# A change to a kernel

A Trainium2 kernel in raw Bass. Each change is traced through the code before it is run; then its result is given, and at the end why.

## The inputs

From the reference program:

~~~python
kernel_name = 'mk_hybrid_d1_jaxref_r8_b0eea7'
~~~

The reference program's inputs, by name, type and shape:

~~~text
L0_attn_a_x: float32 [4, 1024, 128]
L0_attn_a_Wv: float32 [128, 256]
L0_attn_a_bv: float32 [256]
L0_attn_a_Wg: float32 [128, 256]
L0_attn_a_bg: float32 [256]
L0_attn_a_Win: float32 [128, 128]
L0_attn_a_bin_: float32 [128]
L0_attn_a_Wout: float32 [256, 128]
L0_attn_a_bout: float32 [128]
L0_attn_a_g_qq: float32 [128]
L0_attn_a_b_qq: float32 [128]
L0_attn_a_g_qk: float32 [128]
L0_attn_a_b_qk: float32 [128]
L0_attn_a_g_lq: float32 [128]
L0_attn_a_b_lq: float32 [128]
L0_attn_a_g_lk: float32 [128]
L0_attn_a_b_lk: float32 [128]
L0_attn_b_q_w: float32 [16, 64, 128]
L0_attn_b_q_b: float32 [16, 1, 64]
L0_attn_b_k_w: float32 [16, 64, 128]
L0_attn_b_k_b: float32 [16, 1, 64]
L0_attn_b_v_w: float32 [16, 64, 128]
L0_attn_b_v_b: float32 [16, 1, 64]
L0_attn_b_l_w: float32 [128, 1024]
L0_attn_b_l_b: float32 [1, 128]
L0_ffn_Wr: float32 [128, 8]
L0_ffn_W1: float32 [8, 128, 512]
L0_ffn_b1: float32 [8, 512]
L0_ffn_W2: float32 [8, 512, 128]
L0_ffn_b2: float32 [8, 128]
~~~

## The kernel

This version passes the check below. Parts that the changes do not touch are left out, as marked.

~~~python
from contextlib import ExitStack
import concourse.bass as bass
from concourse import mybir
F32 = mybir.dt.float32
F32R = mybir.dt.float32r
BF16 = mybir.dt.bfloat16
U32 = mybir.dt.uint32
I32 = mybir.dt.int32
ALU = mybir.AluOpType
ACT = mybir.ActivationFunctionType
X_AXIS = mybir.AxisListType.X
P = 128
B = 4
S = 1024
T = S // P
HALF = 512
GROUP = 32
INNER = 256
EH = INNER // P
E = 8
CAP = int(S / E * 1.25)
HID = 512
HC = HID // P
SLOTS = E * CAP
ST = SLOTS // P
HEADS = 16
HD = 64
PAIRS = HEADS // 2
EPS = 1e-5
SKIPPED = float(4 * B * SLOTS)
WQ, WK, WV, BQ, BK, BV, WCOLS = 0, P, 2 * P, 3 * P, 3 * P + 1, 3 * P + 2, 4 * P + 2
def bass_hybrid(nc, x, wv, bv, wg, win, wout, bout, cols_a, wr, w1, b1, w2, b2, wqkv, bqk, bvv, wl, bl, out):
    with ExitStack() as keep:
        def sb(name, shape, dt=F32, stack=keep):
            return stack.enter_context(nc.sbuf_tensor(name, shape, dt))
        def sem(name):
            return keep.enter_context(nc.semaphore(name))
        bank = keep.enter_context(nc.psum_tensor("bank", [P, 8, HALF], F32))
        xres = sb("xres", [P, B * T, P])
        xhat = sb("xhat", [P, T, P])
        xhat_r = sb("xhat_r", [P, T, P])
        xT = sb("xT", [P, S])
        ident = sb("ident", [P, P])
        stats = sb("stats", [P, T, 6])
        meanvar = sb("meanvar", [P, T, 2])
        rstd = sb("rstd", [P, T])
# ... lines 47 to 54 left out
        wr_sb = sb("wr_sb", [P, E])
        before = sb("before", [P, P], BF16)
# ... lines 57 to 59 left out
        bl_sb = sb("bl_sb", [P, P])
        bout_sb = sb("bout_sb", [P, P])
        xslots = nc.dram_tensor("xslots", [B * SLOTS, P], F32, kind="Internal").ap()
        yslots = nc.dram_tensor("yslots", [B * SLOTS, P], F32, kind="Internal").ap()
# ... lines 64 to 72 left out
        ln_xhat = sem("ln_xhat")
        ln_tr = sem("ln_tr")
        ln_xT = sem("ln_xT")
        a_xproj, a_gproj, a_vproj, a_lktr = sem("a_xproj"), sem("a_gproj"), sem("a_vproj"), sem("a_lktr")
        a_sq, a_sl, a_kv, a_o, a_out = sem("a_sq"), sem("a_sl"), sem("a_kv"), sem("a_o"), sem("a_out")
        a_xs, a_gs, a_v, a_lkt, a_usq = sem("a_xs"), sem("a_gs"), sem("a_v"), sem("a_lkt"), sem("a_usq")
        a_feat, a_vbias, a_u, a_at = sem("a_feat"), sem("a_vbias"), sem("a_u"), sem("a_at")
        a_state, a_gated, a_res = sem("a_state"), sem("a_gated"), sem("a_res")
        f_lg, f_pos, f_str, f_h, f_y, f_ytr = (sem(n) for n in ("f_lg", "f_pos", "f_str", "f_h", "f_y", "f_ytr"))
        f_sub, f_exp, f_m, f_idx = sem("f_sub"), sem("f_exp"), sem("f_m"), sem("f_idx")
        f_xs, f_ha, f_hd, f_ya, f_ys = (sem(n) for n in ("f_xs", "f_ha", "f_hd", "f_ya", "f_ys"))
        f_sc, f_ld, f_st, f_ga, f_comb = (sem(n) for n in ("f_sc", "f_ld", "f_st", "f_ga", "f_comb"))
# ... lines 85 to 87 left out
        c_ctx, c_out, c_res = sem("c_ctx"), sem("c_out"), sem("c_res")
# ... lines 89 to 91 left out
        def hold(engine, s, value):
            engine.wait_ge(s, value)
            engine.sem_inc(waits, 1)
# ... lines 95 to 99 left out
            def done(self, ins):
                self.n = self.n + 1
                ins.then_inc(self.sem, 1)
            def then(self, ins):
                self.done(ins)
                self.wait()
# ... lines 106 to 113 left out
            c_qk: 2 * T * PAIRS, c_max: 2 * T * PAIRS, c_exp: 2 * T * PAIRS, c_vs: T * PAIRS, c_av: T * PAIRS,
            c_ctx: 2 * PAIRS, c_out: 2 * PAIRS, c_res: 2 * PAIRS,
        }
        def ln_vector(v, step, n, b, xh, bias=None):
            xb = xres[:, bass.ds(b * T, T), :]
            for t in range(T):
                step.done(nc.vector.bn_stats(stats[:, t, :], xres[:, bass.ds(b * T + t, 1), :].rearrange("p a c -> p (a c)")))
            hold(v, dve_step, step.n)
            for t in range(T):
                ins = nc.vector.bn_aggr(meanvar[:, t, :], stats[:, t, :])
            step.then(ins)
            step.then(nc.vector.tensor_scalar(varp[:], meanvar[:, :, 1], EPS, None, ALU.add))
            step.done(nc.vector.tensor_scalar(half_var[:], varp[:], -0.5, None, ALU.mult))
            step.then(nc.vector.tensor_scalar(newton[:].bitcast(I32), varp[:].bitcast(I32), 1, None, ALU.arith_shift_right))
            step.then(nc.vector.tensor_tensor(rstd[:].bitcast(I32), magic[:], newton[:].bitcast(I32), ALU.subtract))
            for _ in range(4):
                step.then(nc.vector.tensor_tensor(newton[:], rstd[:], rstd[:], ALU.mult))
                step.then(nc.vector.tensor_tensor(newton[:], newton[:], half_var[:], ALU.mult))
                step.then(nc.vector.scalar_tensor_tensor(out=rstd[:], in0=newton[:], scalar=1.5, in1=rstd[:],
                                                         op0=ALU.add, op1=ALU.mult))
            v.wait_ge(ln_tr, n * T)
            for t in range(T):
                nc.vector.tensor_scalar(xh[:, t, :], xres[:, bass.ds(b * T + t, 1), :].rearrange("p a c -> p (a c)"),
                                        meanvar[:, t, 0:1], rstd[:, t:t + 1], ALU.subtract, ALU.mult).then_inc(ln_xhat, 1)
            if bias is not None:
                v.wait_ge(ln_xhat, (n + 1) * T)
                step.done(nc.vector.tensor_tensor(xb, xb, bias[:].unsqueeze(1).to_broadcast([P, T, P]), ALU.add))
        def ln_tensor(pe, n, xh):
            for t in range(T):
                pe.wait_ge(ln_xhat, n * T + t + 1)
                nc.tensor.transpose(bank[:, t // 4, (t % 4) * P:(t % 4 + 1) * P], xh[:, t, :], ident[:]).then_inc(ln_tr, 1)
        def ln_scalar(a, n):
            for h in range(2):
                a.wait_ge(ln_tr, n * T + 4 * (h + 1))
                nc.scalar.activation(xT[:, h * HALF:(h + 1) * HALF], bank[:, h, :], ACT.Copy).then_inc(ln_xT, 1)
        def cols(i, n=P):
            return slice(i * n, (i + 1) * n)
        stage_f = keep
# ... lines 152 to 160 left out
        wtok = sb("wtok", [P, 2, T], stack=stage_f)
        wtok_ring = sb("wtok_ring", [P, B, 2 * T], stack=stage_f)
# ... lines 163 to 169 left out
        hT = sb("hT", [P, 2, HC, CAP], stack=stage_f)
        yT = sb("yT", [P, SLOTS], stack=stage_f)
        yg = sb("yg", [P, 2, T, P], stack=stage_f)
        TR = [(2, 0, 4), (3, 4, 8), (4, 8, ST)]
        def over_e(t):
            return t.unsqueeze(2).to_broadcast([P, T, E])
        def route_tensor(pe, m, n):
            ln_tensor(pe, n, xhat_r)
            pe.wait_ge(ln_xT, 2 * n + 2)
            for t in range(T):
                ins = nc.tensor.matmul(bank[:, 0, t * E:(t + 1) * E], xT[:, cols(t)], wr_sb[:], start=True, stop=True)
            ins.then_inc(f_lg, 1)
        def positions(pe, m):
            pe.wait_ge(f_m, m + 1)
            pos = bank[:, 1, 0:T * E].rearrange("p (t e) -> p t e", e=E)
            nc.tensor.matmul(bank[:, 1, 0:T * E], before[:], chosen[:].rearrange("p t e -> p (t e)"), start=True, stop=False)
            for t in range(T - 1):
                ins = nc.tensor.matmul(pos[:, t + 1:T, :], ones[:], chosen[:, t:t + 1, :].to_broadcast([P, T - 1 - t, E]),
                                       start=False, stop=(t == T - 2))
            ins.then_inc(f_pos, 1)
        def experts_tensor(pe, m, between):
            pe.wait_ge(f_ld, 16 * (m + 1))
            for bk, lo, hi in TR:
                for i in range(lo, hi):
                    nc.tensor.transpose(bank[:, bk, cols(i - lo)], slots_sb[:, i, :], ident[:]).then_inc(f_str, 1)
            pe.wait_ge(f_xs, 3 * (m + 1))
            def up(e):
                if e >= 2:
                    pe.wait_ge(f_ha, E * m + e - 1)
                for c in range(HC):
                    ins = nc.tensor.matmul(bank[:, 2 + 2 * (e % 2) + c // 2, cols(c % 2, CAP)], w1_sb[:, e, cols(c)],
                                           xsT[:, cols(e, CAP)], start=True, stop=True)
                    if c % 2:
                        ins.then_inc(f_h, 1)
            def down(e):
                pe.wait_ge(f_ha, E * m + e + 1)
                if e >= 2:
                    pe.wait_ge(f_ya, E * m + e - 1)
                for c in range(HC):
                    ins = nc.tensor.matmul(bank[:, 6 + e % 2, 0:CAP], w2_sb[:, e, c, :], hT[:, e % 2, c, :],
                                           start=(c == 0), stop=(c == HC - 1))
                ins.then_inc(f_y, 1)
            up(0)
            for e in range(1, E):
                up(e)
                down(e - 1)
                if e == 3:
                    between()
            down(E - 1)
            pe.wait_ge(f_ya, E * (m + 1))
            for bk, lo, hi in TR:
                for i in range(lo, hi):
                    nc.tensor.transpose(bank[:, bk, cols(i - lo)], yT[:, cols(i)], ident[:]).then_inc(f_ytr, 1)
        def behind_tensor(pe, m, n, experts):
            route_tensor(pe, m, n)
            if experts:
                experts_tensor(pe, m - 1, lambda: positions(pe, m))
            else:
                positions(pe, m)
        def route_scalar(a, m, n):
            ln_scalar(a, n)
            a.wait_ge(f_sub, m + 1)
            nc.scalar.activation(ex[:], lg[:], ACT.Exp).then_inc(f_exp, 1)
        def experts_scalar(a, m):
            for bk, lo, hi in TR:
                a.wait_ge(f_str, ST * m + hi)
                nc.scalar.activation(xsT[:, lo * P:hi * P], bank[:, bk, 0:(hi - lo) * P], ACT.Copy).then_inc(f_xs, 1)
            def hidden(e):
                if e >= 2:
                    a.wait_ge(f_y, E * m + e - 1)
                for c in range(HC):
                    if c % 2 == 0:
                        a.wait_ge(f_h, 2 * E * m + 2 * e + c // 2 + 1)
                    ins = nc.scalar.activation(hT[:, e % 2, c, :], bank[:, 2 + 2 * (e % 2) + c // 2, cols(c % 2, CAP)],
                                               ACT.Relu, bias=b1_sb[:, e * HC + c:e * HC + c + 1])
                ins.then_inc(f_ha, 1)
            def answer(e):
                a.wait_ge(f_y, E * m + e + 1)
                nc.scalar.activation(yT[:, cols(e, CAP)], bank[:, 6 + e % 2, 0:CAP], ACT.Identity,
                                     bias=b2_sb[:, e:e + 1]).then_inc(f_ya, 1)
            hidden(0)
            for e in range(1, E):
                hidden(e)
                answer(e - 1)
            answer(E - 1)
            for bk, lo, hi in TR:
                a.wait_ge(f_ytr, ST * m + hi)
                nc.scalar.activation(slots_sb[:, lo:hi, :], bank[:, bk, 0:(hi - lo) * P].rearrange("p (t c) -> p t c", c=P),
                                     ACT.Copy).then_inc(f_ys, 1)
        def route_vector(v, step, m, n, b):
            hold(v, f_ld, 16 * m)
            ln_vector(v, step, n, b, xhat_r)
            v.wait_ge(f_lg, m + 1)
            logits = bank[:, 0, 0:T * E].rearrange("p (t e) -> p t e", e=E)
            step.then(nc.vector.tensor_reduce(nmax[:], logits, X_AXIS, ALU.max))
            nc.vector.tensor_tensor(lg[:], logits, over_e(nmax[:]), ALU.subtract).then_inc(f_sub, 1)
            v.wait_ge(f_exp, m + 1)
            step.then(nc.vector.tensor_reduce(rsum[:], ex[:], X_AXIS, ALU.add))
            step.then(nc.vector.reciprocal(rinv[:], rsum[:]))
            step.then(nc.vector.tensor_tensor(pr[:], ex[:], over_e(rinv[:]), ALU.mult))
            p_now = pr
            for k in range(2):
                step.then(nc.vector.tensor_reduce(ptop[:, k, :], p_now[:], X_AXIS, ALU.max))
                step.then(nc.vector.tensor_tensor(eq[:], p_now[:], over_e(ptop[:, k, :]), ALU.is_equal))
                step.then(nc.vector.tensor_tensor(key[:], eq[:], rev[:].unsqueeze(1).to_broadcast([P, T, E]), ALU.mult))
                step.then(nc.vector.tensor_reduce(rk[:], key[:], X_AXIS, ALU.max))
                step.then(nc.vector.tensor_tensor(oh[k][:], key[:], over_e(rk[:]), ALU.is_equal))
                if k == 0:
                    step.then(nc.vector.scalar_tensor_tensor(out=pr2[:], in0=oh[0][:], scalar=-2.0, in1=pr[:],
                                                             op0=ALU.mult, op1=ALU.add))
                    p_now = pr2
            nc.vector.tensor_tensor(chosen[:], oh[0][:], oh[1][:], ALU.add).then_inc(f_m, 1)
            v.wait_ge(f_pos, m + 1)
            pos = bank[:, 1, 0:T * E].rearrange("p (t e) -> p t e", e=E)
            step.done(nc.vector.tensor_scalar(keepmat[:], pos, float(CAP), None, ALU.is_lt))
            step.then(nc.vector.tensor_scalar(tmp[:], pos, float(CAP - 1), None, ALU.min))
            step.then(nc.vector.tensor_tensor(rowmat[:], tmp[:],
                                              rowbase[:, bass.ds(b, 1), :].to_broadcast([P, T, E]), ALU.add))
            for k in range(2):
                step.then(nc.vector.tensor_tensor(tmp[:], oh[k][:], rowmat[:], ALU.mult))
                step.then(nc.vector.tensor_reduce(rowf[:, k, :], tmp[:], X_AXIS, ALU.add))
                step.then(nc.vector.tensor_tensor(tmp[:], oh[k][:], keepmat[:], ALU.mult))
                step.then(nc.vector.tensor_reduce(kept[:, k, :], tmp[:], X_AXIS, ALU.add))
            step.done(nc.vector.tensor_copy(row_ring[:, bass.ds(b, 1), :].rearrange("p a c -> p (a c)"),
                                            rowf[:].rearrange("p k t -> p (k t)")))
            step.then(nc.vector.tensor_scalar(skip[:], kept[:], -SKIPPED, SKIPPED, ALU.mult, ALU.add))
            step.done(nc.vector.tensor_tensor(wtok_ring[:, bass.ds(b, 1), :].rearrange("p a c -> p (a c)"),
                                              ptop[:].rearrange("p k t -> p (k t)"), kept[:].rearrange("p k t -> p (k t)"), ALU.mult))
            nc.vector.tensor_tensor(row_s[:], rowf[:], skip[:], ALU.add).then_inc(f_idx, 1)
        ROUTE_STEPS = 4 + 5 + 1 + 5 + 3 + 8 + 3
        LN_STEPS = T + 1 + 4 + 12
        def combine_vector(v, step, m, b):
            step.then(nc.vector.tensor_copy(wtok[:].rearrange("p k t -> p (k t)"),
                                            wtok_ring[:, bass.ds(b, 1), :].rearrange("p a c -> p (a c)")))
            v.wait_ge(f_ga, 256 * m)
            for k in range(2):
                for t in range(T):
                    xr = xres[:, bass.ds(b * T + t, 1), :].rearrange("p a c -> p (a c)")
                    ins = nc.vector.scalar_tensor_tensor(out=xr, in0=yg[:, k, t, :], scalar=wtok[:, k, t:t + 1], in1=xr,
                                                         op0=ALU.mult, op1=ALU.add)
                    ins.then_inc(f_comb, 1)
                hold(v, f_comb, 2 * T * m + T * (k + 1))
        def scatter(p, m):
            hold(p, f_idx, m + 1)
            for k in range(2):
                for t in range(T):
                    nc.gpsimd.indirect_dma_start(out=xslots[:, :], out_offset=bass.IndirectOffsetOnAxis(ap=row_s[:, k, t:t + 1], axis=0),
                                                 in_=xhat_r[:, t, :], in_offset=None,
                                                 bounds_check=B * SLOTS - 1, oob_is_err=False).then_inc(f_sc, 16)
        def gather(p, step, m, b):
            hold(p, f_comb, 2 * T * m)
# ... lines 321 to 355 left out
        gatedT = sb("gatedT", [P, EH, S], stack=stage_a)
        KV_BANK = [2, 2, 3, 3, 4, 4, 5]
        def a_tensor(pe, r, n):
            ln_tensor(pe, n, xhat)
            pe.wait_ge(f_ys, 3 * max(r - 1, 1) if isinstance(r, int) else 3 * (r - 1))
            for h in range(2):
                pe.wait_ge(ln_xT, 2 * n + h + 1)
                nc.tensor.matmul(bank[:, 2 + h, :], win_sb[:], xT[:, cols(h, HALF)], start=True, stop=True).then_inc(a_xproj, 1)
            for e in range(EH):
                for h in range(2):
                    nc.tensor.matmul(bank[:, 4 + 2 * e + h, :], wg_sb[:, cols(e)], xT[:, cols(h, HALF)],
                                     start=True, stop=True).then_inc(a_gproj, 1)
            for t in range(T):
                if t == 4:
                    pe.wait_ge(a_xs, 2 * r + 2)
                nc.tensor.matmul(bank[:, t // 2, cols(t % 2, INNER)], xT[:, cols(t)], wv_sb[:],
                                 start=True, stop=True).then_inc(a_vproj, 1)
            pe.wait_ge(a_gs, 4 * r + 2)
            pe.wait_ge(a_feat, 4 * r + 1)
            for t in range(T):
                nc.tensor.transpose(bank[:, 4 + t // 4, cols(t % 4)], lkT[:, cols(t)], ident[:]).then_inc(a_lktr, 1)
            pe.wait_ge(a_gs, 4 * r + 4)
            pe.wait_ge(a_feat, 4 * r + 3)
            for t in range(T):
                nc.tensor.matmul(bank[:, 6 + t // 4, cols(t % 4)], qkT[:, cols(t)], qqT[:, cols(t)],
                                 start=True, stop=True).then_inc(a_sq, 1)
            pe.wait_ge(a_feat, 4 * r + 4)
            pe.wait_ge(a_vbias, 4 * r + 2)
# ... lines 384 to 404 left out
                    ins = nc.tensor.matmul(bank[:, 2 + t // 4, cols(t % 4)], gatedT[:, e, cols(t)], wout_sb[:, e, :],
                                           start=(e == 0), stop=(e == EH - 1))
                ins.then_inc(a_out, 1)
        def a_scalar(a, r, n):
            ln_scalar(a, n)
            for h in range(2):
                a.wait_ge(a_xproj, 2 * r + h + 1)
                nc.scalar.activation(base[:, cols(h, HALF)], bank[:, 2 + h, :], ACT.Silu, bias=ca[:, 2:3]).then_inc(a_xs, 1)
            for e in range(EH):
                for h in range(2):
                    a.wait_ge(a_gproj, 4 * r + 2 * e + h + 1)
                    nc.scalar.activation(gateT[:, e, cols(h, HALF)], bank[:, 4 + 2 * e + h, :], ACT.Silu,
                                         bias=ca[:, e:e + 1]).then_inc(a_gs, 1)
            for k in range(4):
                a.wait_ge(a_vbias, 4 * r + k + 1)
                nc.scalar.activation(vact[:, 2 * k:2 * k + 2, :], vpre[:, 2 * k:2 * k + 2, :], ACT.Silu).then_inc(a_v, 1)
            for h in range(2):
                a.wait_ge(a_lktr, T * r + 4 * (h + 1))
                nc.scalar.activation(lk[:, 4 * h:4 * h + 4, :], bank[:, 4 + h, :].rearrange("p (t c) -> p t c", c=P),
                                     ACT.Copy).then_inc(a_lkt, 1)
            for h in range(2):
                a.wait_ge(a_u, 2 * r + h + 1)
                nc.scalar.activation(relu_sq[:, cols(h, HALF)], relu_m[:, cols(h, HALF)], ACT.Square).then_inc(a_usq, 1)
        def a_vector(v, step, r, n, b):
            ln_vector(v, step, n, b, xhat, bout_sb)
            v.wait_ge(a_xs, 2 * r + 2)
            for dst, c in ((lkT, 9), (qkT, 5), (qqT, 3), (lqT, 7)):
                nc.vector.tensor_scalar(dst[:], base[:], ca[:, c:c + 1], ca[:, c + 1:c + 2], ALU.mult, ALU.add).then_inc(a_feat, 1)
            for k in range(4):
                v.wait_ge(a_vproj, T * r + 2 * (k + 1))
                nc.vector.tensor_tensor(vpre[:, 2 * k:2 * k + 2, :], bank[:, k, :].rearrange("p (t c) -> p t c", c=INNER),
                                        bv_sb[:].unsqueeze(1).to_broadcast([P, 2, INNER]), ALU.add).then_inc(a_vbias, 1)
            for h in range(2):
                v.wait_ge(a_sq, T * r + 4 * (h + 1))
                nc.vector.scalar_tensor_tensor(
                    out=relu_m[:, cols(h, HALF)].rearrange("p (t c) -> p t c", c=P),
                    in0=bank[:, 6 + h, :].rearrange("p (t c) -> p t c", c=P), scalar=0.0,
                    in1=m_quad[:].unsqueeze(1).to_broadcast([P, 4, P]), op0=ALU.max, op1=ALU.mult).then_inc(a_u, 1)
            for h in range(2):
                v.wait_ge(a_sl, T * r + 4 * (h + 1))
                step.done(nc.vector.tensor_tensor(
                    lin_m[:, cols(h, HALF)].rearrange("p (t c) -> p t c", c=P),
                    bank[:, h, :].rearrange("p (t c) -> p t c", c=P),
                    m_lin[:].unsqueeze(1).to_broadcast([P, 4, P]), ALU.mult))
            step.wait()
            for h in range(2):
                v.wait_ge(a_usq, 2 * r + h + 1)
                nc.vector.tensor_tensor(attnT[:, cols(h, HALF)], relu_sq[:, cols(h, HALF)], lin_m[:, cols(h, HALF)],
                                        ALU.add).then_inc(a_at, 1)
            for t in range(1, T):
                v.wait_ge(a_kv, 7 * r + min(t + t % 2, T - 1))
                kv = bank[:, KV_BANK[t - 1], cols((t - 1) % 2, INNER)]
                if t == 1:
                    nc.vector.tensor_copy(state[:, t, :], kv).then_inc(a_state, 1)
                else:
                    v.wait_ge(a_state, 7 * r + t - 1)
                    nc.vector.tensor_tensor(state[:, t, :], kv, state[:, t - 1, :], ALU.add).then_inc(a_state, 1)
            for e in range(EH):
                for h in range(2):
                    v.wait_ge(a_o, 2 * T * r + T * e + 4 * (h + 1))
                    nc.vector.tensor_tensor(gatedT[:, e, cols(h, HALF)], bank[:, (6 if e == 0 else 0) + h, :],
                                            gateT[:, e, cols(h, HALF)], ALU.mult).then_inc(a_gated, 1)
            for h in range(2):
                v.wait_ge(a_out, T * r + 4 * (h + 1))
                xr = xres[:, bass.ds(b * T + 4 * h, 4), :]
                nc.vector.tensor_tensor(xr, bank[:, 2 + h, :].rearrange("p (t c) -> p t c", c=P), xr, ALU.add).then_inc(a_res, 1)
            hold(v, a_res, 2 * r + 2)
# ... lines 472 to 485 left out
        SC = [(0, 1), (2, 3)]
        CX = (4, 5)
        PJ = (6, 7)
        SPAN = 2 * T
# ... lines 490 to 518 left out
        def out_vector(v, pi, b, n):
            v.wait_ge(c_out, 2 * pi + n + 1)
            if n == 0:
                v.wait_ge(c_res, 2 * pi)
            xr = xres[:, bass.ds(b * T + 4 * n, 4), :]
            nc.vector.tensor_tensor(xr, bank[:, PJ[n], :].rearrange("p (t c) -> p t c", c=P), xr, ALU.add).then_inc(c_res, 1)
# ... lines 525 to 558 left out
        def scores(pe, par, j, g, first=False):
# ... lines 560 to 578 left out
        def score_max(v, g, s):
            for h in range(2):
                v.wait_ge(c_qk, 2 * g + h + 1)
                nc.vector.tensor_reduce(nmx[:, 2 * s + h:2 * s + h + 1], bank[:, SC[h][0]:SC[h][0] + 2, :],
                                        mybir.AxisListType.XY, ALU.max, negate=True).then_inc(c_max, 1)
        def score_exp(a, g, s):
            for h in range(2):
                a.wait_ge(c_max, 2 * g + h + 1)
                nc.scalar.activation(prob[s][h][:].rearrange("p (n c) -> p n c", c=HALF), bank[:, SC[h][0]:SC[h][0] + 2, :],
                                     ACT.Exp, bias=nmx[:, 2 * s + h:2 * s + h + 1],
                                     accum_out=zsum[:, 2 * s + h:2 * s + h + 1]).then_inc(c_exp, 1)
# ... lines 590 to 596 left out
        def steps_of(g0, pair0):
            for s in range(SPAN):
                yield s, s // T, s % T, g0 + s, pair0 + s // T
# ... lines 600 to 613 left out
        def ctx_evac(a, pi):
            a.wait_ge(c_av, T * (pi + 1))
            a.wait_ge(c_out, 2 * pi)
            for n in range(2):
                nc.scalar.activation(ctxT[:, cols(n, HALF)], bank[:, CX[n], :], ACT.Copy).then_inc(c_ctx, 1)
        def c_body_scalar(a, g0, pair0, first, last):
            for s, par, j, g, pi in steps_of(g0, pair0):
                if j == 0 and not (first and par == 0):
# ... lines 622 to 625 left out
                    if j == 0 or (last and par == 1):
                        a.wait_ge(c_av, g)
                    score_exp(a, g + 1, (j + 1) % 2)
        def c_body_vector(v, step, g0, pair0, b, first, last):
            for s, par, j, g, pi in steps_of(g0, pair0):
                if not (last and s == SPAN - 1):
                    score_max(v, g + 1, (j + 1) % 2)
                if j == 0 and not first:
                    out_vector(v, pi - 2, b, 1)
                if 1 <= j < 7 and not (last and par == 1):
                    proj_lo(v, 1 - par, pi + 1, j - 1)
                if j == T - 1 and not (first and par == 0):
                    out_vector(v, pi - 1, b, 0)
                if not (last and s == SPAN - 1):
                    v.wait_ge(c_av, g)
                    scale_v(v, step, (par + (j + 1) // T) % 2, (j + 1) % T, g + 1)
        MIDDLE = PAIRS // 2 - 2
        def c_tensor(pe, r, n):
            ln_tensor(pe, n, xhat)
            pe.wait_ge(ln_xT, 2 * n + 2)
            pe.wait_ge(f_ys, 3 * (r + B - 1))
            g0, p0 = PAIRS * T * r, PAIRS * r
            for k in range(6):
                project(pe, 0, p0, k)
            pe.wait_ge(c_dup, 32 * (p0 + 1))
            pe.wait_ge(c_pev, 6 * p0 + 4)
            scores(pe, 0, 0, g0, first=True)
            c_body_tensor(pe, g0, p0, 0, True, False)
            with pe.Fori(1, 1 + MIDDLE) as it:
                c_body_tensor(pe, g0 + SPAN * it, p0 + 2 * it, 2 * it, False, False)
            it = 1 + MIDDLE
            c_body_tensor(pe, g0 + SPAN * it, p0 + 2 * it, 2 * it, False, True)
            for h in range(2):
                out_tensor(pe, p0 + PAIRS - 1, PAIRS - 1, h, True)
        def c_scalar(a, r, n):
            ln_scalar(a, n)
            g0, p0 = PAIRS * T * r, PAIRS * r
            for k in range(4):
                proj_hi(a, 0, p0, k)
            score_exp(a, g0, 0)
            c_body_scalar(a, g0, p0, True, False)
            with a.Fori(1, 1 + MIDDLE) as it:
                c_body_scalar(a, g0 + SPAN * it, p0 + 2 * it, False, False)
            it = 1 + MIDDLE
            c_body_scalar(a, g0 + SPAN * it, p0 + 2 * it, False, True)
            ctx_evac(a, p0 + PAIRS - 1)
        def c_vector(v, step, r, n, b):
            ln_vector(v, step, n, b, xhat, bl_sb)
            g0, p0 = PAIRS * T * r, PAIRS * r
            for k in range(6):
                proj_lo(v, 0, p0, k)
            score_max(v, g0, 0)
            scale_v(v, step, 0, 0, g0)
            begin = step.n
            c_body_vector(v, step, g0, p0, b, True, False)
            with v.Fori(1, 1 + MIDDLE) as it:
                step.n = begin + SPAN * it
                c_body_vector(v, step, g0 + SPAN * it, p0 + 2 * it, b, False, False)
            it = 1 + MIDDLE
            step.n = begin + SPAN * it
            c_body_vector(v, step, g0 + SPAN * it, p0 + 2 * it, b, False, True)
            out_vector(v, p0 + PAIRS - 2, b, 1)
            for h in range(2):
                out_vector(v, p0 + PAIRS - 1, b, h)
            hold(v, c_res, 2 * (p0 + PAIRS))
        def stage_pair(sp, pi, pair_row, par):
            hold(sp, c_pev, 6 * (pi - 1))
            sp.dma_start(ws[par][:], wall[:, bass.ds(pair_row, 1), :].rearrange("p a c -> p (a c)")).then_inc(c_stage[par], 16)
        def c_sync(sp, r, pair_loads):
            p0 = PAIRS * r
# ... lines 696 to 706 left out
        ITER_A = [0, 1]
        @block.sync
        def _(sp):
            xv = x.rearrange("(t p) c -> p t c", p=P)
            sp.dma_start(xres[:, 0:T, :], xv[:, 0:T, :]).then_inc(load_x0, 16)
            for dst, src in ((win_sb, win), (ca, cols_a), (wg_sb, wg), (wv_sb, wv)):
                sp.dma_start(dst[:], src).then_inc(load_a, 16)
            sp.dma_start(bout_sb[:], bout.partition_broadcast(P)).then_inc(load_a, 16)
            sp.dma_start(bv_sb[:], bv.partition_broadcast(P)).then_inc(load_a, 16)
            sp.dma_start(wout_sb[:], wout.rearrange("(e p) c -> p e c", p=P)).then_inc(load_a, 16)
            sp.dma_start(xres[:, T:, :], xv[:, T:, :]).then_inc(load_x, 16)
            sp.dma_start(wr_sb[:], wr).then_inc(load_f, 16)
            sp.dma_start(bl_sb[:], bl.partition_broadcast(P)).then_inc(load_f, 16)
            sp.dma_start(b1_sb[:], b1).then_inc(load_f, 16)
            sp.dma_start(b2_sb[:], b2).then_inc(load_f, 16)
            sp.wait_ge(zeroed, ZEROED)
            sp.dma_start(w1_sb[:], w1.rearrange("e p h -> p e h")).then_inc(load_f, 16)
            sp.dma_start(w2_sb[:], w2.rearrange("e (c p) n -> p e c n", p=P)).then_inc(load_f, 16)
            load_slots(sp, 1, 0)
            store_slots(sp, 1, 0)
            with sp.Fori(2, B) as b:
                load_slots(sp, b, b - 1)
                store_slots(sp, b, b - 1)
            sp.wait_ge(a_res, 2 * (B + 1))
            sp.dma_start(wall[:, :, 0:3 * P], wqkv).then_inc(load_c, 16)
            sp.dma_start(wall[:, :, BQ:BQ + 2], bqk).then_inc(load_c, 16)
            sp.dma_start(wall[:, :, BV:BV + P], bvv.partition_broadcast(P)).then_inc(load_c, 16)
            sp.dma_start(wl_sb[:], wl).then_inc(load_c, 16)
            sp.wait_ge(scaled, 1)
            with sp.Fori(0, B) as b:
                c_sync(sp, b + 1, lambda: load_slots(sp, B + b, (b + B - 1) % B))
                store_slots(sp, B + b, (b + B - 1) % B)
            load_slots(sp, 2 * B, B - 1)
            for b in range(B):
                if b == B - 2:
                    store_slots(sp, 2 * B, B - 1)
                sp.wait_ge(f_comb, 2 * T * (B + b + 2))
                sp.dma_start(out[b * S:(b + 1) * S, :].rearrange("(t p) c -> p t c", p=P),
                             xres[:, b * T:(b + 1) * T, :]).then_inc(stored, 16)
            sp.wait_ge(stored, 16 * B)
# ... lines 747 to 793 left out
        def _(a):
            a.wait_ge(consts, 1)
            a.wait_ge(load_a, 112)
            for k in ITER_A:
                a_scalar(a, k + 1, 2 * k + 1)
                route_scalar(a, k + 1, 2 * k + 2)
                if k == 1:
                    a.wait_ge(load_f, 96)
                    experts_scalar(a, k)
            with a.Fori(2, B) as b:
                a_scalar(a, b + 1, 2 * b + 1)
                route_scalar(a, b + 1, 2 * b + 2)
                experts_scalar(a, b)
            with a.Fori(0, B) as b:
                c_scalar(a, b + 1, 2 * (B + b) + 1)
                route_scalar(a, B + b + 1, 2 * (B + b) + 2)
                experts_scalar(a, B + b)
            experts_scalar(a, 2 * B)
        @block.vector
        def _(v):
            v.wait_ge(consts, 1)
            v.wait_ge(load_x0, 16)
            v.wait_ge(load_a, 112)
            step = Steps(v, dve_step)
            for k in ITER_A:
                a_vector(v, step, k + 1, 2 * k + 1, k)
                if k == 0:
                    v.wait_ge(load_x, 16)
                    v.wait_ge(zeroed, ZEROED)
                route_vector(v, step, k + 1, 2 * k + 2, k)
            begin, per = step.n, 2 * LN_STEPS + 3 + ROUTE_STEPS + 1
            with v.Fori(2, B) as b:
                step.n = begin + (b - 2) * per
                a_vector(v, step, b + 1, 2 * b + 1, b)
                route_vector(v, step, b + 1, 2 * b + 2, b)
                combine_vector(v, step, b - 1, b - 2)
            step.n = begin + (B - 2) * per
            v.wait_ge(load_c, 64)
            step.done(nc.vector.tensor_scalar(wall[:, :, WQ:WQ + P], wall[:, :, WQ:WQ + P], HD ** -0.5, None, ALU.mult))
            nc.vector.tensor_scalar(wall[:, :, BQ:BQ + 1], wall[:, :, BQ:BQ + 1], HD ** -0.5, None, ALU.mult).then_inc(scaled, 1)
            begin, per = step.n, 2 * LN_STEPS + 1 + PAIRS * T + ROUTE_STEPS + 1
            with v.Fori(0, B) as b:
                step.n = begin + b * per
                c_vector(v, step, b + 1, 2 * (B + b) + 1, b)
                route_vector(v, step, B + b + 1, 2 * (B + b) + 2, b)
                combine_vector(v, step, B + b - 1, (b + 2) % B)
            step.n = begin + B * per
            combine_vector(v, step, 2 * B - 1, B - 2)
            combine_vector(v, step, 2 * B, B - 1)
        @block.tensor
        def _(pe):
            pe.wait_ge(consts, 1)
            pe.wait_ge(load_a, 112)
            for k in ITER_A:
                a_tensor(pe, k + 1, 2 * k + 1)
                if k == 0:
                    pe.wait_ge(load_f, 96)
                behind_tensor(pe, k + 1, 2 * k + 2, k > 0)
            with pe.Fori(2, B) as b:
                a_tensor(pe, b + 1, 2 * b + 1)
                behind_tensor(pe, b + 1, 2 * b + 2, True)
            with pe.Fori(0, B) as b:
                c_tensor(pe, b + 1, 2 * (B + b) + 1)
                behind_tensor(pe, B + b + 1, 2 * (B + b) + 2, True)
            experts_tensor(pe, 2 * B, lambda: None)
ZEROED = 2 * 16 * (B * ST // T)
def kernel(**inputs):
    import numpy as np
    import concourse.bacc as bacc
    from concourse.bass_utils import run_bass_kernel_spmd
    def get(name):
        return np.asarray(inputs["L0_" + name])
    def attn(name):
        return get("attn_a_" + name)
# ... lines 868 to 880 left out
    args = {n: nc.dram_tensor("in_" + n, a.shape, mybir.dt.from_np(a.dtype), kind="ExternalInput").ap() for n, a in arrays.items()}
    result = nc.dram_tensor("out_x", (B * S, P), F32, kind="ExternalOutput").ap()
# ... lines 883 to 886 left out
~~~

## The check

Each version is built for the chip and then run in the instruction-level simulator with its race detector on. The run must end, and the outputs must be finite and agree with the reference within bounds. A version can fail by a data race, a semaphore race, a deadlock, NaN or inf, wrong values, a read of memory that it has not written, or a refusal by the build. The simulator fills memory that was never written with NaN and refuses most reads of bytes that still belong to an earlier tile.

## Change 1, to the kernel above

~~~diff
--- before.py
+++ after.py
@@ -40,6 +40,7 @@
         xhat = sb("xhat", [P, T, P])
         xhat_r = sb("xhat_r", [P, T, P])
         xT = sb("xT", [P, S])
+        xT_r = sb("xT_r", [P, S])
         ident = sb("ident", [P, P])
         stats = sb("stats", [P, T, 6])
         meanvar = sb("meanvar", [P, T, 2])
@@ -114,8 +115,7 @@
             c_qk: 2 * T * PAIRS, c_max: 2 * T * PAIRS, c_exp: 2 * T * PAIRS, c_vs: T * PAIRS, c_av: T * PAIRS,
             c_ctx: 2 * PAIRS, c_out: 2 * PAIRS, c_res: 2 * PAIRS,
         }
-        def ln_vector(v, step, n, b, xh, bias=None):
-            xb = xres[:, bass.ds(b * T, T), :]
+        def ln_vector(v, step, n, b, xh):
             for t in range(T):
                 step.done(nc.vector.bn_stats(stats[:, t, :], xres[:, bass.ds(b * T + t, 1), :].rearrange("p a c -> p (a c)")))
             hold(v, dve_step, step.n)
@@ -131,21 +131,23 @@
                 step.then(nc.vector.tensor_tensor(newton[:], newton[:], half_var[:], ALU.mult))
                 step.then(nc.vector.scalar_tensor_tensor(out=rstd[:], in0=newton[:], scalar=1.5, in1=rstd[:],
                                                          op0=ALU.add, op1=ALU.mult))
-            v.wait_ge(ln_tr, n * T)
+            if not (isinstance(n, int) and n == 1):
+                v.wait_ge(ln_tr, (n - 1) * T)
             for t in range(T):
                 nc.vector.tensor_scalar(xh[:, t, :], xres[:, bass.ds(b * T + t, 1), :].rearrange("p a c -> p (a c)"),
                                         meanvar[:, t, 0:1], rstd[:, t:t + 1], ALU.subtract, ALU.mult).then_inc(ln_xhat, 1)
-            if bias is not None:
-                v.wait_ge(ln_xhat, (n + 1) * T)
-                step.done(nc.vector.tensor_tensor(xb, xb, bias[:].unsqueeze(1).to_broadcast([P, T, P]), ALU.add))
-        def ln_tensor(pe, n, xh):
+        def bias_vector(v, step, n, b, bias):
+            xb = xres[:, bass.ds(b * T, T), :]
+            v.wait_ge(ln_xhat, (n + 1) * T)
+            step.done(nc.vector.tensor_tensor(xb, xb, bias[:].unsqueeze(1).to_broadcast([P, T, P]), ALU.add))
+        def ln_tensor(pe, n, xh, bk):
             for t in range(T):
                 pe.wait_ge(ln_xhat, n * T + t + 1)
-                nc.tensor.transpose(bank[:, t // 4, (t % 4) * P:(t % 4 + 1) * P], xh[:, t, :], ident[:]).then_inc(ln_tr, 1)
-        def ln_scalar(a, n):
+                nc.tensor.transpose(bank[:, bk + t // 4, (t % 4) * P:(t % 4 + 1) * P], xh[:, t, :], ident[:]).then_inc(ln_tr, 1)
+        def ln_scalar(a, n, dst, bk):
             for h in range(2):
                 a.wait_ge(ln_tr, n * T + 4 * (h + 1))
-                nc.scalar.activation(xT[:, h * HALF:(h + 1) * HALF], bank[:, h, :], ACT.Copy).then_inc(ln_xT, 1)
+                nc.scalar.activation(dst[:, h * HALF:(h + 1) * HALF], bank[:, bk + h, :], ACT.Copy).then_inc(ln_xT, 1)
         def cols(i, n=P):
             return slice(i * n, (i + 1) * n)
         stage_f = keep
@@ -170,14 +172,14 @@
         hT = sb("hT", [P, 2, HC, CAP], stack=stage_f)
         yT = sb("yT", [P, SLOTS], stack=stage_f)
         yg = sb("yg", [P, 2, T, P], stack=stage_f)
+        LN_ROUTE, LN_MAIN = 0, 5
         TR = [(2, 0, 4), (3, 4, 8), (4, 8, ST)]
         def over_e(t):
             return t.unsqueeze(2).to_broadcast([P, T, E])
-        def route_tensor(pe, m, n):
-            ln_tensor(pe, n, xhat_r)
+        def logits_tensor(pe, m, n):
             pe.wait_ge(ln_xT, 2 * n + 2)
             for t in range(T):
-                ins = nc.tensor.matmul(bank[:, 0, t * E:(t + 1) * E], xT[:, cols(t)], wr_sb[:], start=True, stop=True)
+                ins = nc.tensor.matmul(bank[:, 0, t * E:(t + 1) * E], xT_r[:, cols(t)], wr_sb[:], start=True, stop=True)
             ins.then_inc(f_lg, 1)
         def positions(pe, m):
             pe.wait_ge(f_m, m + 1)
@@ -187,7 +189,7 @@
                 ins = nc.tensor.matmul(pos[:, t + 1:T, :], ones[:], chosen[:, t:t + 1, :].to_broadcast([P, T - 1 - t, E]),
                                        start=False, stop=(t == T - 2))
             ins.then_inc(f_pos, 1)
-        def experts_tensor(pe, m, between):
+        def experts_tensor(pe, m, beside):
             pe.wait_ge(f_ld, 16 * (m + 1))
             for bk, lo, hi in TR:
                 for i in range(lo, hi):
@@ -213,24 +215,52 @@
             for e in range(1, E):
                 up(e)
                 down(e - 1)
-                if e == 3:
-                    between()
+                beside(e)
             down(E - 1)
             pe.wait_ge(f_ya, E * (m + 1))
             for bk, lo, hi in TR:
                 for i in range(lo, hi):
                     nc.tensor.transpose(bank[:, bk, cols(i - lo)], yT[:, cols(i)], ident[:]).then_inc(f_ytr, 1)
-        def behind_tensor(pe, m, n, experts):
-            route_tensor(pe, m, n)
-            if experts:
-                experts_tensor(pe, m - 1, lambda: positions(pe, m))
+        def behind_tensor(pe, m, n, with_experts):
+            def beside(e):
+                if e == 3:
+                    ln_tensor(pe, n, xhat_r, LN_ROUTE)
+                if e == 5:
+                    logits_tensor(pe, m, n)
+            if with_experts:
+                experts_tensor(pe, m - 1, beside)
             else:
-                positions(pe, m)
-        def route_scalar(a, m, n):
-            ln_scalar(a, n)
+                beside(3)
+                beside(5)
+            ln_tensor(pe, n + 1, xhat, LN_MAIN)
+            positions(pe, m)
+        def last_behind_tensor(pe, m, n):
+            def beside(e):
+                if e == 3:
+                    positions(pe, m)
+            ln_tensor(pe, n, xhat_r, LN_ROUTE)
+            logits_tensor(pe, m, n)
+            experts_tensor(pe, m - 1, beside)
+        def probs_scalar(a, m):
             a.wait_ge(f_sub, m + 1)
             nc.scalar.activation(ex[:], lg[:], ACT.Exp).then_inc(f_exp, 1)
-        def experts_scalar(a, m):
+        def behind_scalar(a, m, n, with_experts):
+            def beside(e):
+                if e == 3:
+                    ln_scalar(a, n, xT_r, LN_ROUTE)
+                if e == 6:
+                    probs_scalar(a, m)
+            if with_experts:
+                experts_scalar(a, m - 1, beside)
+            else:
+                beside(3)
+                beside(6)
+            ln_scalar(a, n + 1, xT, LN_MAIN)
+        def last_behind_scalar(a, m, n):
+            ln_scalar(a, n, xT_r, LN_ROUTE)
+            probs_scalar(a, m)
+            experts_scalar(a, m - 1, lambda e: None)
+        def experts_scalar(a, m, beside):
             for bk, lo, hi in TR:
                 a.wait_ge(f_str, ST * m + hi)
                 nc.scalar.activation(xsT[:, lo * P:hi * P], bank[:, bk, 0:(hi - lo) * P], ACT.Copy).then_inc(f_xs, 1)
@@ -251,14 +281,16 @@
             for e in range(1, E):
                 hidden(e)
                 answer(e - 1)
+                beside(e)
             answer(E - 1)
             for bk, lo, hi in TR:
                 a.wait_ge(f_ytr, ST * m + hi)
                 nc.scalar.activation(slots_sb[:, lo:hi, :], bank[:, bk, 0:(hi - lo) * P].rearrange("p (t c) -> p t c", c=P),
                                      ACT.Copy).then_inc(f_ys, 1)
-        def route_vector(v, step, m, n, b):
+        def route_norm_vector(v, step, m, n, b):
             hold(v, f_ld, 16 * m)
             ln_vector(v, step, n, b, xhat_r)
+        def route_vector(v, step, m, b):
             v.wait_ge(f_lg, m + 1)
             logits = bank[:, 0, 0:T * E].rearrange("p (t e) -> p t e", e=E)
             step.then(nc.vector.tensor_reduce(nmax[:], logits, X_AXIS, ALU.max))
@@ -298,17 +330,21 @@
             nc.vector.tensor_tensor(row_s[:], rowf[:], skip[:], ALU.add).then_inc(f_idx, 1)
         ROUTE_STEPS = 4 + 5 + 1 + 5 + 3 + 8 + 3
         LN_STEPS = T + 1 + 4 + 12
+        def combine_tiles(v, step, m, b, k, tiles):
+            if k == 0 and tiles[0] == 0:
+                step.then(nc.vector.tensor_copy(wtok[:].rearrange("p k t -> p (k t)"),
+                                                wtok_ring[:, bass.ds(b, 1), :].rearrange("p a c -> p (a c)")))
+                hold(v, f_ga, 256 * m)
+            if k == 1 and tiles[0] == 0:
+                hold(v, f_comb, 2 * T * m + T)
+            for t in tiles:
+                xr = xres[:, bass.ds(b * T + t, 1), :].rearrange("p a c -> p (a c)")
+                nc.vector.scalar_tensor_tensor(out=xr, in0=yg[:, k, t, :], scalar=wtok[:, k, t:t + 1], in1=xr,
+                                               op0=ALU.mult, op1=ALU.add).then_inc(f_comb, 1)
         def combine_vector(v, step, m, b):
-            step.then(nc.vector.tensor_copy(wtok[:].rearrange("p k t -> p (k t)"),
-                                            wtok_ring[:, bass.ds(b, 1), :].rearrange("p a c -> p (a c)")))
-            v.wait_ge(f_ga, 256 * m)
             for k in range(2):
-                for t in range(T):
-                    xr = xres[:, bass.ds(b * T + t, 1), :].rearrange("p a c -> p (a c)")
-                    ins = nc.vector.scalar_tensor_tensor(out=xr, in0=yg[:, k, t, :], scalar=wtok[:, k, t:t + 1], in1=xr,
-                                                         op0=ALU.mult, op1=ALU.add)
-                    ins.then_inc(f_comb, 1)
-                hold(v, f_comb, 2 * T * m + T * (k + 1))
+                combine_tiles(v, step, m, b, k, range(T))
+            hold(v, f_comb, 2 * T * (m + 1))
         def scatter(p, m):
             hold(p, f_idx, m + 1)
             for k in range(2):
@@ -356,15 +392,17 @@
         gatedT = sb("gatedT", [P, EH, S], stack=stage_a)
         KV_BANK = [2, 2, 3, 3, 4, 4, 5]
         def a_tensor(pe, r, n):
-            ln_tensor(pe, n, xhat)
-            pe.wait_ge(f_ys, 3 * max(r - 1, 1) if isinstance(r, int) else 3 * (r - 1))
+            if not (isinstance(r, int) and r <= 2):
+                pe.wait_ge(f_ys, 3 * (r - 1))
             for h in range(2):
                 pe.wait_ge(ln_xT, 2 * n + h + 1)
                 nc.tensor.matmul(bank[:, 2 + h, :], win_sb[:], xT[:, cols(h, HALF)], start=True, stop=True).then_inc(a_xproj, 1)
+            pe.wait_ge(ln_xT, 2 * n + 2)
             for e in range(EH):
                 for h in range(2):
                     nc.tensor.matmul(bank[:, 4 + 2 * e + h, :], wg_sb[:, cols(e)], xT[:, cols(h, HALF)],
                                      start=True, stop=True).then_inc(a_gproj, 1)
+            pe.wait_ge(f_idx, r)
             for t in range(T):
                 if t == 4:
                     pe.wait_ge(a_xs, 2 * r + 2)
@@ -405,8 +443,8 @@
                     ins = nc.tensor.matmul(bank[:, 2 + t // 4, cols(t % 4)], gatedT[:, e, cols(t)], wout_sb[:, e, :],
                                            start=(e == 0), stop=(e == EH - 1))
                 ins.then_inc(a_out, 1)
-        def a_scalar(a, r, n):
-            ln_scalar(a, n)
+            pe.wait_ge(a_res, 2 * r + 2)
+        def a_scalar(a, r):
             for h in range(2):
                 a.wait_ge(a_xproj, 2 * r + h + 1)
                 nc.scalar.activation(base[:, cols(h, HALF)], bank[:, 2 + h, :], ACT.Silu, bias=ca[:, 2:3]).then_inc(a_xs, 1)
@@ -426,7 +464,7 @@
                 a.wait_ge(a_u, 2 * r + h + 1)
                 nc.scalar.activation(relu_sq[:, cols(h, HALF)], relu_m[:, cols(h, HALF)], ACT.Square).then_inc(a_usq, 1)
         def a_vector(v, step, r, n, b):
-            ln_vector(v, step, n, b, xhat, bout_sb)
+            bias_vector(v, step, n, b, bout_sb)
             v.wait_ge(a_xs, 2 * r + 2)
             for dst, c in ((lkT, 9), (qkT, 5), (qqT, 3), (lqT, 7)):
                 nc.vector.tensor_scalar(dst[:], base[:], ca[:, c:c + 1], ca[:, c + 1:c + 2], ALU.mult, ALU.add).then_inc(a_feat, 1)
@@ -626,7 +664,7 @@
                     if j == 0 or (last and par == 1):
                         a.wait_ge(c_av, g)
                     score_exp(a, g + 1, (j + 1) % 2)
-        def c_body_vector(v, step, g0, pair0, b, first, last):
+        def c_body_vector(v, step, g0, pair0, b, first, last, m=None, b_comb=None):
             for s, par, j, g, pi in steps_of(g0, pair0):
                 if not (last and s == SPAN - 1):
                     score_max(v, g + 1, (j + 1) % 2)
@@ -639,9 +677,10 @@
                 if not (last and s == SPAN - 1):
                     v.wait_ge(c_av, g)
                     scale_v(v, step, (par + (j + 1) // T) % 2, (j + 1) % T, g + 1)
+                if last and par == 1:
+                    combine_tiles(v, step, m, b_comb, j // 4, [2 * (j % 4), 2 * (j % 4) + 1])
         MIDDLE = PAIRS // 2 - 2
         def c_tensor(pe, r, n):
-            ln_tensor(pe, n, xhat)
             pe.wait_ge(ln_xT, 2 * n + 2)
             pe.wait_ge(f_ys, 3 * (r + B - 1))
             g0, p0 = PAIRS * T * r, PAIRS * r
@@ -657,8 +696,8 @@
             c_body_tensor(pe, g0 + SPAN * it, p0 + 2 * it, 2 * it, False, True)
             for h in range(2):
                 out_tensor(pe, p0 + PAIRS - 1, PAIRS - 1, h, True)
-        def c_scalar(a, r, n):
-            ln_scalar(a, n)
+            pe.wait_ge(c_res, 2 * (p0 + PAIRS))
+        def c_scalar(a, r):
             g0, p0 = PAIRS * T * r, PAIRS * r
             for k in range(4):
                 proj_hi(a, 0, p0, k)
@@ -669,8 +708,8 @@
             it = 1 + MIDDLE
             c_body_scalar(a, g0 + SPAN * it, p0 + 2 * it, False, True)
             ctx_evac(a, p0 + PAIRS - 1)
-        def c_vector(v, step, r, n, b):
-            ln_vector(v, step, n, b, xhat, bl_sb)
+        def c_vector(v, step, r, n, b, b_comb):
+            bias_vector(v, step, n, b, bl_sb)
             g0, p0 = PAIRS * T * r, PAIRS * r
             for k in range(6):
                 proj_lo(v, 0, p0, k)
@@ -683,7 +722,7 @@
                 c_body_vector(v, step, g0 + SPAN * it, p0 + 2 * it, b, False, False)
             it = 1 + MIDDLE
             step.n = begin + SPAN * it
-            c_body_vector(v, step, g0 + SPAN * it, p0 + 2 * it, b, False, True)
+            c_body_vector(v, step, g0 + SPAN * it, p0 + 2 * it, b, False, True, r + B - 2, b_comb)
             out_vector(v, p0 + PAIRS - 2, b, 1)
             for h in range(2):
                 out_vector(v, p0 + PAIRS - 1, b, h)
@@ -794,56 +833,66 @@
         def _(a):
             a.wait_ge(consts, 1)
             a.wait_ge(load_a, 112)
+            ln_scalar(a, 1, xT, LN_MAIN)
             for k in ITER_A:
-                a_scalar(a, k + 1, 2 * k + 1)
-                route_scalar(a, k + 1, 2 * k + 2)
+                a_scalar(a, k + 1)
                 if k == 1:
                     a.wait_ge(load_f, 96)
-                    experts_scalar(a, k)
+                behind_scalar(a, k + 1, 2 * k + 2, k > 0)
             with a.Fori(2, B) as b:
-                a_scalar(a, b + 1, 2 * b + 1)
-                route_scalar(a, b + 1, 2 * b + 2)
-                experts_scalar(a, b)
-            with a.Fori(0, B) as b:
-                c_scalar(a, b + 1, 2 * (B + b) + 1)
-                route_scalar(a, B + b + 1, 2 * (B + b) + 2)
-                experts_scalar(a, B + b)
-            experts_scalar(a, 2 * B)
+                a_scalar(a, b + 1)
+                behind_scalar(a, b + 1, 2 * b + 2, True)
+            with a.Fori(0, B - 1) as b:
+                c_scalar(a, b + 1)
+                behind_scalar(a, B + b + 1, 2 * (B + b) + 2, True)
+            c_scalar(a, B)
+            last_behind_scalar(a, 2 * B, 4 * B)
+            experts_scalar(a, 2 * B, lambda e: None)
         @block.vector
         def _(v):
             v.wait_ge(consts, 1)
             v.wait_ge(load_x0, 16)
             v.wait_ge(load_a, 112)
             step = Steps(v, dve_step)
+            ln_vector(v, step, 1, 0, xhat)
             for k in ITER_A:
                 a_vector(v, step, k + 1, 2 * k + 1, k)
                 if k == 0:
                     v.wait_ge(load_x, 16)
                     v.wait_ge(zeroed, ZEROED)
-                route_vector(v, step, k + 1, 2 * k + 2, k)
+                route_norm_vector(v, step, k + 1, 2 * k + 2, k)
+                ln_vector(v, step, 2 * k + 3, k + 1, xhat)
+                route_vector(v, step, k + 1, k)
             begin, per = step.n, 2 * LN_STEPS + 3 + ROUTE_STEPS + 1
             with v.Fori(2, B) as b:
                 step.n = begin + (b - 2) * per
                 a_vector(v, step, b + 1, 2 * b + 1, b)
-                route_vector(v, step, b + 1, 2 * b + 2, b)
                 combine_vector(v, step, b - 1, b - 2)
+                route_norm_vector(v, step, b + 1, 2 * b + 2, b)
+                ln_vector(v, step, 2 * b + 3, (b + 1) % B, xhat)
+                route_vector(v, step, b + 1, b)
             step.n = begin + (B - 2) * per
             v.wait_ge(load_c, 64)
             step.done(nc.vector.tensor_scalar(wall[:, :, WQ:WQ + P], wall[:, :, WQ:WQ + P], HD ** -0.5, None, ALU.mult))
             nc.vector.tensor_scalar(wall[:, :, BQ:BQ + 1], wall[:, :, BQ:BQ + 1], HD ** -0.5, None, ALU.mult).then_inc(scaled, 1)
             begin, per = step.n, 2 * LN_STEPS + 1 + PAIRS * T + ROUTE_STEPS + 1
-            with v.Fori(0, B) as b:
+            with v.Fori(0, B - 1) as b:
                 step.n = begin + b * per
-                c_vector(v, step, b + 1, 2 * (B + b) + 1, b)
-                route_vector(v, step, B + b + 1, 2 * (B + b) + 2, b)
-                combine_vector(v, step, B + b - 1, (b + 2) % B)
-            step.n = begin + B * per
+                c_vector(v, step, b + 1, 2 * (B + b) + 1, b, (b + 2) % B)
+                route_norm_vector(v, step, B + b + 1, 2 * (B + b) + 2, b)
+                ln_vector(v, step, 2 * (B + b) + 3, b + 1, xhat)
+                route_vector(v, step, B + b + 1, b)
+            step.n = begin + (B - 1) * per
+            c_vector(v, step, B, 4 * B - 1, B - 1, 1)
+            route_norm_vector(v, step, 2 * B, 4 * B, B - 1)
+            route_vector(v, step, 2 * B, B - 1)
             combine_vector(v, step, 2 * B - 1, B - 2)
             combine_vector(v, step, 2 * B, B - 1)
         @block.tensor
         def _(pe):
             pe.wait_ge(consts, 1)
             pe.wait_ge(load_a, 112)
+            ln_tensor(pe, 1, xhat, LN_MAIN)
             for k in ITER_A:
                 a_tensor(pe, k + 1, 2 * k + 1)
                 if k == 0:
@@ -852,10 +901,12 @@
             with pe.Fori(2, B) as b:
                 a_tensor(pe, b + 1, 2 * b + 1)
                 behind_tensor(pe, b + 1, 2 * b + 2, True)
-            with pe.Fori(0, B) as b:
+            with pe.Fori(0, B - 1) as b:
                 c_tensor(pe, b + 1, 2 * (B + b) + 1)
                 behind_tensor(pe, B + b + 1, 2 * (B + b) + 2, True)
-            experts_tensor(pe, 2 * B, lambda: None)
+            c_tensor(pe, B, 4 * B - 1)
+            last_behind_tensor(pe, 2 * B, 4 * B)
+            experts_tensor(pe, 2 * B, lambda e: None)
 ZEROED = 2 * 16 * (B * ST // T)
 def kernel(**inputs):
     import numpy as np
~~~

### Trace

1. Hunks in order.
- New SBUF `xT_r`, 4 KiB per partition.
- `ln_vector` loses its bias add (now `bias_vector`), and its `ln_tr` wait drops from `n * T` to `(n - 1) * T`.
- `ln_tensor`/`ln_scalar` take a bank base: `LN_ROUTE` uses banks 0,1 and `LN_MAIN` banks 5,6. `ln_scalar` also takes a destination.
- `route_tensor` becomes `logits_tensor`, reading `xT_r`. Callbacks `beside` run inside the expert loops on PE and ACT. The next main LN runs after the experts. A `last_behind_*` pair is added.
- `route_vector` splits. The combine splits into `combine_tiles`, issued in the last C body.
- `a_tensor` gains waits on `ln_xT`, `f_idx` and `a_res`; `c_tensor` gains `c_res`. `f_ys` is skipped for r <= 2.
- Drivers get a prologue LN; the C loop runs B-1 trips plus a static last trip.

2. Semaphore bases. The first LN is n=1 and waits `ln_xhat >= n*T+t+1 = 9`; the first `a_xs` wait is 2r+2 = 4. Counters therefore begin with one round preset, as the dictionary tail `c_qk: 2 * T * PAIRS` indicates. `scatter` for m=1 needs `f_idx` 2 from one increment, so `f_idx` starts at 1 and `pe.wait_ge(f_idx, r)` at r=1 passes; at r=2 it needs route 1. That closes.

3. Is `(n-1)*T` enough for `xhat`? Odd n writes `xhat`, even n `xhat_r`. n=3 waits for 16, which is preset 8 plus the 8 transposes of n=1, the previous reader of `xhat`. n=4 waits 24: n=1..2 are done. For `xhat_r` the scatter also reads it; `hold(v, f_ld, 16 * m)` still precedes the write, so load m-1, hence scatter m-1, is past. Enough.

4. `xT` and `xT_r`. `ln_scalar(n+1, xT)` waits on `ln_tr` from transposes that PE issues after all `a_tensor` or `c_tensor` reads. The Trainium skill's TensorE page says matmuls start and complete in program order. `xT_r` is written by `ln_scalar(a, n, xT_r, LN_ROUTE)` before `logits_tensor` reads it under `ln_xT >= 2n+2`.

5. Banks 0,1 at `beside(3)`. Experts use 2-4 (TR), 2-5 (up), 6-7 (down). Earlier users of 0,1 are the gated `o` outputs or scores; the added `a_res` and `c_res` waits put DVE past them. Logits write bank 0 only after `ln_xT 2n+2`, so ACT has read both. Positions write bank 1 after `f_m`, which follows the logits.

6. Banks 5,6 at `ln_tensor(pe, n + 1, xhat, LN_MAIN)`. Bank 5 was read by `hidden(7)`; `down(7)` waited `f_ha`. Bank 6 was read by `answer(6)`; `f_ya >= E*(m+1)` was waited. `yT` transposes go to 2,3,4. With no experts (k=0), `a_res` covers `o` in 6,7 and state in 5.

7. Next `a_tensor`: xproj writes 2,3. r=3 waits `f_ys` 6, and experts(1) brings 3 to 6. r=1,2 have no prior experts, and at r=2 `a_res` frees 2,3. gproj overwrites 5,6 after `ln_xT 2n+2`. vproj at banks 0,1 waits `f_idx r`, after DVE has read logits and positions. `c_tensor` lost the implicit order of writing 0,1 behind `ln_xhat`; it now reaches `scores` after `c_pev`, and `proj_lo` on DVE comes after `route_vector`. The bodies of `project`, `scores`, `proj_lo` are left out, but six `proj_lo` calls match `6 * p0`.

8. Can the callbacks deadlock? PE at e=3: up(3), down(2), transposes needing only DVE `ln_xhat`. ACT: hidden(3), answer(2), then `ln_scalar` needing those transposes. PE e=4: down(3) needs hidden(3), already done. e=5: down(4) needs hidden(4), after `ln_scalar`; then logits need `ln_xT`, available. ACT e=6: hidden(6) and answer(5) need PE up(6), down(5), reachable; then `probs_scalar` needs `f_sub`, from DVE after route norm, the next LN (waiting only `ln_tr` n*T, old) and `f_lg`. PE stands behind probs from `down(7)` on, which needs hidden(7), queued on ACT after probs; but the logits that probs need were issued at e=5, and `positions` comes last. No cycle. In `last_behind_*` ACT does probs before experts and PE does logits before experts, positions at e=3; no cycle.

9. Step counts. LN: 8+1+4+12 = 25. Route: 1+3+11+3+8+3 = 29, equal to `ROUTE_STEPS`. A trip: bias 1, lin 2, two LNs, route, combine copy 1 = `per`. C trip: bias 1, scales 1+16*4-1 = 64, combine copy 1 in the last static body, two LNs, route = `per`. The last trip drops one LN, statically counted afterwards.

10. Combine data order. A b=2 combines batch 0 (m=1), b=3 batch 1, C b=0 batch 2, b=1 batch 3, b=2 batch 0, b=3 batch 1 (`c_vector(v, step, B, 4 * B - 1, B - 1, 1)`), tail 2 and 3. The early LN of batch 0 is at A b=3, of batches 1,2,3 at C b=0,1,2: each already combined. m = r+B-2 = B+b-1, as before.

11. Tiles: j=0..3 cover k=0 tiles 0..7, j=4..7 k=1. `hold(v, f_comb, 2 * T * m + T)` orders k=1 after k=0. No `f_comb` hold follows at the end, but later `out_vector` instructions and `hold(v, c_res, ...)` do; the skill's PSUM page calls the VectorE queue strict FIFO, and the next LN passes that hold. `bias_vector` waits `ln_xhat (n+1)*T`, reached by the LN issued earlier.

12. Does waiting `f_ga 256*m` before the route starve? Gather m=B+b-1 needs the store of experts(B+b-1), run in the previous trip, and `store_slots` for it precedes in the sync loop. The GpSimd block's order of gather and scatter is left out; if scatter of the current trip came first, this would be circular. The printed dependences alone form no cycle, so nothing is claimed from it.

13. WAR on `meanvar`, `rstd` with two LNs back to back: the second `hold(v, dve_step, step.n)` comes after later DVE instructions, so earlier reads are over before `bn_aggr` writes. The SBUF total cannot be formed; growth is 4 KiB.

14. No fault stands. The riskiest new accesses are the LN transposes in banks 5,6, closed by `pe.wait_ge(f_ya, E * (m + 1))` and `pe.wait_ge(ln_xT, 2 * n + 2)`, and the earlier combine, whose remaining doubt lies in unprinted GpSimd order. The forecast is a pass, with deadlock as the main residual.

Verdict before the run: it passes the check (chance of passing: 77 in 100).

### Result

The version passed the check.

## Why change 1 passed

A near version failed with a data race:

~~~text
PsumBankConflict: PSUM bank conflict (core 0): DVE READ(bank) and the earlier PE WRITE(bank) both use PSUM bank 2, partitions 0-31, and nothing orders them: the earlier instruction is PE instruction #225 and engine DVE is only synchronized with PE instructions through #214.
Prior Instruction I-7278 :  PE Matmult out=[dt.float32@bank_set+1280:[[4096, 128], [1, 128]]] in=[dt.float32@ident_set:[[128, 128], [1, 128]], dt.float32@slots_sb_set+256:[[1280, 128], [1, 128]]] start_tensor_calc=True stop_tensor_calc=True is_transpose=True tile_size=(128, 128) tile_position=(0, 0)  update:S[f_str]++1
[cut]
~~~

From that version to this one:

~~~diff
--- before.py
+++ after.py
@@ -444,4 +444,5 @@
                                            start=(e == 0), stop=(e == EH - 1))
                 ins.then_inc(a_out, 1)
+            pe.wait_ge(a_res, 2 * r + 2)
         def a_scalar(a, r):
             for h in range(2):
@@ -696,4 +697,5 @@
             for h in range(2):
                 out_tensor(pe, p0 + PAIRS - 1, PAIRS - 1, h, True)
+            pe.wait_ge(c_res, 2 * (p0 + PAIRS))
         def c_scalar(a, r):
             g0, p0 = PAIRS * T * r, PAIRS * r
~~~

The place most easily broken is bank 2 at the end of `a_tensor`. Its last matmuls write `bank[:, 2 + t // 4, ...]`, and DVE reads those banks in the residual add that increments `a_res`. PE then enters `experts_tensor`, whose first `TR` entry, `(2, 0, 4)`, transposes `slots_sb` into bank 2.

In the passing kernel `route_tensor` came first. Its `ln_tensor` waited on `ln_xhat`, which DVE raised only after `hold(v, a_res, 2 * r + 2)`, so the wait ordered the banks by accident. The change moves that `ln_tensor` to `e == 3`, behind the transposes. What remains in front, `pe.wait_ge(f_ld, 16 * (m + 1))`, concerns DMA loads. The new `pe.wait_ge(a_res, 2 * r + 2)` restores the order.

The near version lacks that line, and the `c_res` wait in `c_tensor` as well. Its message names a PE transpose at `bank_set+1280`: 1280 = 2*512 + 256, bank 2, tile i=2, matching `slots_sb_set+256`. DVE is synchronized only through #214, before #225. The printed part names no DVE instruction, but the numbers fit the residual add for h=0: with #225 the third transpose, the sixteen output matmuls are #207 to #222, and #214 ends the half that this add awaits through `a_out`. The first trip with experts is k=1.

The rule, that two engines must not use one bank and quadrant unordered, comes from the message. The Trainium skill's PSUM page agrees and says colliding reads mostly return wrong data.

On a chip. No chip run of this version is shown, and a pass in the simulator leaves that open.

The trace in hindsight. The forecast was right, on partly the right cause. Steps 5 to 7 decided it by crediting `a_res`, but for banks 0,1, for 5 to 7 when no experts run, and for 2,3 at r=2. None asked about the `slots_sb` transposes into bank 2, which the near version shows to be the danger; step 14 ranked banks 5,6 and the combine instead.

The recounts hold: LN 25, route 29, scales 64, `ln_tr` 16 and 24.

Step 7 guessed that six `proj_lo` calls match `6 * p0`; step 12 rested on left-out GpSimd order; step 3 partly on `load_slots`. The pass settles, in the simulator, the deadlock doubt of step 12, and, in the build, the space left open in step 13.

To carry over. When a block that opens with a semaphore wait is moved later on PE, list the PSUM banks written by the code that now runs first, and check that each still waits for the other engine's last read of that bank.
